# A change to a kernel

A Trainium2 kernel in Tile. Each change is traced through the code before it is run; then its result is given, and at the end why.

## The inputs

From the reference program:

~~~python
kernel_name = 'mk_adj_preln_d4_adj_256_0ea14e'
~~~

The reference program's inputs, by name, type and shape:

~~~text
x: float32 [64, 256, 256]
adj: int32 [64, 256, 256]
L0_gnn_Wq: float32 [256, 256]
L0_gnn_Wk: float32 [256, 256]
L0_gnn_Wv: float32 [256, 256]
L0_gnn_Wo: float32 [256, 256]
L0_gnn_bo: float32 [256]
L1_gnn_W: float32 [256, 256]
L1_gnn_a: float32 [512, 1]
L2_gnn_weight: float32 [3, 256, 256]
L2_gnn_w_ih: float32 [768, 256]
L2_gnn_w_hh: float32 [768, 256]
L2_gnn_b_ih: float32 [768]
L2_gnn_b_hh: float32 [768]
L3_gnn_W: float32 [256, 256]
L3_gnn_b: float32 [256]
L3_gnn_a: float32 [4, 128]
~~~

## The kernel

This version passes the check below.

~~~python
import math
from contextlib import ExitStack
import concourse.bass as bass
import concourse.tile as tile
from concourse import mybir
from concourse.masks import make_identity
from concourse._compat import with_exitstack
FP = mybir.dt.float32
I32 = mybir.dt.int32
AF = mybir.ActivationFunctionType
ALU = mybir.AluOpType
AX = mybir.AxisListType
P = 128
EPS = 1e-5
BIG = 3.0e38
FILL0 = -1.0e9
FILL = -9.0e15
ALPHA = 0.2
@with_exitstack
def tile_adj_preln_d4(
    ctx: ExitStack,
    tc: tile.TileContext,
    x: bass.AP,
    adj: bass.AP,
    wq: bass.AP,
    wk: bass.AP,
    wv: bass.AP,
    wo: bass.AP,
    bo: bass.AP,
    w1: bass.AP,
    a1: bass.AP,
    ggw: bass.AP,
    w_ih: bass.AP,
    w_hh: bass.AP,
    b_ih: bass.AP,
    b_hh: bass.AP,
    w3: bass.AP,
    b3: bass.AP,
    a3: bass.AP,
    out: bass.AP,
):
    nc = tc.nc
    B, N, D = x.shape
    NL = ggw.shape[0]
    H0, H3 = 8, a3.shape[0]
    D0, C3 = D // H0, D // H3
    assert N == 2 * P and D == 2 * P and B % 2 == 0 and H0 == 8 and H3 == 4
    T = 4
    N2 = 2 * N
    SCALE = 1.0 / math.sqrt(D0)
    const = ctx.enter_context(tc.tile_pool(name="const", bufs=1))
    io = ctx.enter_context(tc.tile_pool(name="io", bufs=4))
    psum = ctx.enter_context(tc.tile_pool(name="psum", bufs=4, space=bass.MemoryType.PSUM))
    def bank2(name):
        return psum.tile([P, 2, 512], FP, tag="ps", name=name)
    def flat(ap):
        return ap.rearrange("p a b -> p (a b)")
    mm = nc.tensor.matmul
    def loads(p):
        xt = io.tile([P, T, D], FP, tag="x", name=f"x_{p}")
        at = io.tile([P, T, N], I32, tag="adj", name=f"adj_{p}")
        nc.sync.dma_start(xt, x[2 * p : 2 * p + 2].rearrange("g (c p) d -> p (g c) d", p=P))
        nc.sync.dma_start(at, adj[2 * p : 2 * p + 2].rearrange("g (c p) d -> p (g c) d", p=P))
        return xt, at
    loaded = {0: loads(0)}
    ident = const.tile([P, P], FP, name="ident")
    make_identity(nc, ident)
    mhalf = const.tile([P, T], FP, name="mhalf")
    nc.vector.memset(mhalf, -0.5)
    def load_w(name, w):
        t = const.tile([P, w.shape[0] // P, w.shape[1]], FP, name=name)
        nc.sync.dma_start(t, w.rearrange("(k p) o -> p k o", p=P))
        return t
    wq_sb = load_w("wq_sb", wq)
    wk_sb = load_w("wk_sb", wk)
    wv_sb = load_w("wv_sb", wv)
    wo_sb = load_w("wo_sb", wo)
    gg_sb = const.tile([P, NL, 2, D], FP, name="gg_sb")
    for l in range(NL):
        nc.sync.dma_start(gg_sb[:, l], ggw[l].rearrange("(k p) o -> p k o", p=P))
    def row_bcast(dst, vec):
        n = vec.shape[0]
        nc.sync.dma_start(
            dst, bass.AP(tensor=vec.tensor, offset=vec.offset, ap=[[0, P], [1, n]])
        )
    bo_bc = const.tile([P, D], FP, name="bo_bc")
    row_bcast(bo_bc, bo)
    w1a = const.tile([P, 2, D + 1], FP, name="w1a")
    nc.sync.dma_start(w1a[:, :, 0:D], w1.rearrange("(k p) o -> p k o", p=P))
    wa1_bc = const.tile([P, 2, P], FP, name="wa1_bc")
    w3a = const.tile([P, 2, D + H3], FP, name="w3a")
    wdst_bc = const.tile([P, 2, H3, P], FP, name="wdst_bc")
    b3a_bc = const.tile([P, D + H3], FP, name="b3a_bc")
    row_bcast(b3a_bc[:, 0:D], b3)
    wihT = const.tile([P, 2, 3 * D], FP, name="wihT")
    whhT = const.tile([P, 2, 3 * D], FP, name="whhT")
    brz = const.tile([P, 4], FP, name="brz")
    bih_sb = const.tile([P, 6], FP, name="bih_sb")
    bhh_sb = const.tile([P, 6], FP, name="bhh_sb")
    nc.sync.dma_start(bih_sb, b_ih.rearrange("(k p) -> p k", p=P))
    nc.sync.dma_start(bhh_sb, b_hh.rearrange("(k p) -> p k", p=P))
    with tc.tile_pool(name="prep", bufs=1) as prep:
        def transposed(dst, src, rows):
            n = rows // P
            for k in range(2):
                for o in range(0, n, 4):
                    m = min(4, n - o)
                    ps = bank2(f"tw_{k}_{o}")
                    for i in range(m):
                        nc.tensor.transpose(
                            ps[:, 0, i * P : (i + 1) * P],
                            src[:, o + i, k * P : (k + 1) * P],
                            ident,
                        )
                    nc.vector.tensor_copy(dst[:, k, o * P : (o + m) * P], ps[:, 0, 0 : m * P])
        for w, wT, nm in ((w_ih, wihT, "wih_sb"), (w_hh, whhT, "whh_sb")):
            t = prep.tile([P, 6, D], FP, tag="wg", bufs=2, name=nm)
            nc.sync.dma_start(t, w.rearrange("(k p) d -> p k d", p=P))
            transposed(wT, t, 3 * D)
        nc.vector.tensor_add(brz, bih_sb[:, 0:4], bhh_sb[:, 0:4])
        nc.vector.tensor_scalar_mul(brz, brz, 0.5)
        w1T = prep.tile([P, 2, D], FP, name="w1T")
        transposed(w1T, w1a, D)
        a1_sb = prep.tile([P, 2, 2], FP, name="a1_sb")
        nc.sync.dma_start(a1_sb.rearrange("p w k -> p (w k)"), a1.rearrange("(c p) e -> p (c e)", p=P))
        for f in range(2):
            ps = bank2(f"wa_{f}")
            for k in range(2):
                mm(ps[:, 0, 0:2], w1T[:, k, f * P : (f + 1) * P], a1_sb[:, :, k], start=k == 0, stop=k == 1)
            wa = prep.tile([P, 2], FP, tag="wa", bufs=2, name=f"wa_sb_{f}")
            nc.vector.tensor_copy(wa, ps[:, 0, 0:2])
            nc.vector.tensor_copy(wa1_bc[:, f, :], wa[:, 0:1].to_broadcast([P, P]))
            nc.vector.tensor_copy(w1a[:, f, D : D + 1], wa[:, 1:2])
        w3_sb = prep.tile([P, 2, D], FP, name="w3_sb")
        nc.sync.dma_start(w3_sb, w3.rearrange("(k p) o -> p k o", p=P))
        transposed(w3a, w3_sb, D)
        blk = prep.tile([P, 2, 2, H3], FP, name="blk")
        nc.vector.memset(blk, 0.0)
        for h in range(H3):
            r0 = (h * C3) % P
            for w in range(2):
                nc.sync.dma_start(
                    blk[r0 : r0 + C3, h * C3 // P, w, h : h + 1],
                    a3[h : h + 1, w * C3 : (w + 1) * C3].rearrange("o c -> c o"),
                )
        for f in range(2):
            ps = bank2(f"w3s_{f}")
            for k in range(2):
                mm(
                    ps[:, 0, 0 : 2 * H3],
                    w3_sb[:, k, f * P : (f + 1) * P],
                    blk[:, k].rearrange("p w h -> p (w h)"),
                    start=k == 0,
                    stop=k == 1,
                )
            nc.vector.tensor_copy(w3a[:, f, D : D + H3], ps[:, 0, 0:H3])
            ws = prep.tile([P, H3], FP, tag="ws", bufs=2, name=f"ws_{f}")
            nc.vector.tensor_copy(ws, ps[:, 0, H3 : 2 * H3])
            nc.vector.tensor_copy(wdst_bc[:, f], ws.unsqueeze(2).to_broadcast([P, H3, P]))
        b3_sb = prep.tile([P, 2], FP, name="b3_sb")
        nc.sync.dma_start(b3_sb, b3.rearrange("(k p) -> p k", p=P))
        b3_w = prep.tile([P, 2, P], FP, name="b3_w")
        nc.vector.tensor_copy(b3_w, b3_sb.unsqueeze(2).to_broadcast([P, 2, P]))
        blk_s = prep.tile([P, 2, H3], FP, name="blk_s")
        nc.vector.tensor_add(blk_s, blk[:, :, 0, :], blk[:, :, 1, :])
        ps = bank2("b3s")
        for k in range(2):
            mm(ps[:, 0, 0:H3], b3_w[:, k, :], blk_s[:, k, :], start=k == 0, stop=k == 1)
        nc.vector.tensor_copy(b3a_bc[:, D : D + H3], ps[:, 0, 0:H3])
    work = ctx.enter_context(tc.tile_pool(name="work", bufs=2))
    small = ctx.enter_context(tc.tile_pool(name="small", bufs=4))
    def w4(name):
        return work.tile([P, T, D], FP, tag="w4", bufs=17, name=name)
    def w4T(name):
        return w4(name).rearrange("p (a b) d -> p a (b d)", a=2)
    def w8(name):
        return work.tile([P, H0, N], FP, tag="w8", bufs=4, name=name)
    def mask(name):
        return work.tile([P, T, N], FP, tag="mask", bufs=2, name=name)
    def norm_relu_T(xt, nm):
        st = small.tile([P, T, 6], FP, tag="st", name=f"st_{nm}")
        mv = small.tile([P, T, 2], FP, tag="mv", name=f"mv_{nm}")
        for t in range(T):
            nc.vector.bn_stats(st[:, t, :], xt[:, t, :])
        for t in range(T):
            nc.vector.bn_aggr(mv[:, t, :], st[:, t, :])
        rs = small.tile([P, T], FP, tag="rs", name=f"rs_{nm}")
        nc.gpsimd.tensor_scalar_add(rs, mv[:, :, 1], EPS)
        nc.gpsimd.tensor_tensor(rs, rs, mhalf, ALU.pow)
        xn = w4(f"xn_{nm}")
        for t in range(T):
            nc.vector.tensor_scalar(
                xn[:, t, :], xt[:, t, :], mv[:, t, 0:1], rs[:, t : t + 1], ALU.subtract, ALU.mult
            )
        yield
        ps = bank2(f"psn_{nm}")
        for k in range(2):
            for t in range(T):
                nc.tensor.transpose(ps[:, k, t * P : (t + 1) * P], xn[:, t, k * P : (k + 1) * P], ident)
        hT = work.tile([P, 2, N2], FP, tag="hT", bufs=4, name=f"hT_{nm}")
        nc.scalar.activation(hT, ps, AF.Relu)
        return hT
    def token_mm(rhs, hT, ps4):
        for t in range(T):
            for k in range(2):
                mm(ps4[t], hT[:, k, t * P : (t + 1) * P], rhs[:, k, :], start=k == 0, stop=k == 1)
    def token_ps(name):
        ps = bank2(name)
        v = ps.rearrange("p a (b d) -> p (a b) d", d=D)
        return v, [v[:, t, :] for t in range(T)]
    def exp_rows(e, n, zs, nm):
        mx = small.tile([P, n], FP, tag=f"mx{n}", name=f"mx_{nm}")
        nc.vector.tensor_reduce(mx, e, AX.X, ALU.max, negate=True)
        for i in range(n):
            nc.scalar.activation(
                e[:, i, :], e[:, i, :], AF.Exp, bias=mx[:, i : i + 1], accum_out=zs[:, i : i + 1]
            )
    def layer0(xt, at, p):
        mb0 = mask(f"mb0_{p}")
        nc.vector.tensor_scalar(mb0, at, 0.0, BIG, ALU.is_gt, ALU.mult)
        nc.gpsimd.tensor_scalar_add(mb0, mb0, FILL0)
        hT = yield from norm_relu_T(xt, f"0_{p}")
        nc.gpsimd.tensor_add(xt, xt, bo_bc.unsqueeze(1).to_broadcast([P, T, D]))
        yield
        qk = []
        for w, nm in ((wq_sb, "q"), (wk_sb, "k")):
            ps = bank2(f"ps{nm}_{p}")
            for o in range(2):
                for k in range(2):
                    mm(ps[:, o, :], w[:, k, o * P : (o + 1) * P], hT[:, k, :], start=k == 0, stop=k == 1)
            t = w4T(f"{nm}T_{p}")
            nc.scalar.copy(t, ps)
            qk.append(t)
        qT, kT = qk
        psv, psv4 = token_ps(f"psv_{p}")
        token_mm(wv_sb, hT, psv4)
        v = w4(f"v_{p}")
        nc.vector.tensor_copy(v, psv)
        yield
        ctxs = w4(f"ctxs_{p}")
        def scores(t):
            g = t // 2
            s = w8(f"s_{p}_{t}")
            for half in range(2):
                ps = bank2(f"pss_{p}_{t}_{half}")
                for cc in range(2):
                    for j in range(2):
                        r = (2 * half + j) * D0
                        mm(
                            ps[:, j, cc * N : (cc + 1) * N],
                            qT[r : r + D0, cc, t * P : (t + 1) * P],
                            kT[r : r + D0, cc, g * N : (g + 1) * N],
                            start=True,
                            stop=True,
                        )
                nc.vector.scalar_tensor_tensor(
                    s[:, 4 * half : 4 * half + 4, :],
                    ps.rearrange("p a (b d) -> p (a b) d", d=N),
                    SCALE,
                    mb0[:, t : t + 1, :].to_broadcast([P, 4, N]),
                    ALU.mult,
                    ALU.min,
                )
            zs = small.tile([P, H0], FP, tag="zs8", name=f"zs0_{p}_{t}")
            exp_rows(s, H0, zs, f"0_{p}_{t}")
            return s, zs
        def attend(t, s, zs):
            g = t // 2
            pT = w8(f"pT_{p}_{t}").rearrange("p h (c d) -> p h c d", c=2)
            for half in range(2):
                ps = bank2(f"pst_{p}_{t}_{half}")
                psr = ps.rearrange("p a (b d) -> p (a b) d", d=P)
                for i in range(4):
                    for c in range(2):
                        nc.tensor.transpose(
                            psr[:, 2 * i + c, :], s[:, 4 * half + i, c * P : (c + 1) * P], ident
                        )
                dst = pT[:, 4 * half : 4 * half + 4].rearrange("p h c d -> p (h c d)")
                if half:
                    nc.scalar.copy(dst, flat(ps))
                else:
                    nc.vector.tensor_copy(dst, flat(ps))
            rz = small.tile([P, H0], FP, tag="rz8", name=f"rz0_{p}_{t}")
            nc.vector.reciprocal(rz, zs)
            ps = bank2(f"psc_{p}_{t}")
            for i in range(H0):
                h = 4 * (i % 2) + i // 2
                for c in range(2):
                    mm(
                        ps[:, 0, h * D0 : (h + 1) * D0],
                        pT[:, i, c, :],
                        v[:, 2 * g + c, h * D0 : (h + 1) * D0],
                        start=c == 0,
                        stop=c == 1,
                    )
            nc.vector.tensor_tensor(
                ctxs[:, t, :].rearrange("p (c h d) -> p c h d", c=2, d=D0),
                ps[:, 0, 0:D].rearrange("p (c h d) -> p c h d", c=2, d=D0),
                rz.rearrange("p (h c) -> p c h", c=2).unsqueeze(3).to_broadcast([P, 2, 4, D0]),
                ALU.mult,
            )
        before = None
        for t in range(T):
            now = (t, *scores(t))
            yield
            if before is not None:
                attend(*before)
                yield
            before = now
        attend(*before)
        yield
        ps = bank2(f"psct_{p}")
        for k in range(2):
            for t in range(T):
                nc.tensor.transpose(ps[:, k, t * P : (t + 1) * P], ctxs[:, t, k * P : (k + 1) * P], ident)
        cT = w4T(f"cT_{p}")
        nc.scalar.copy(cT, ps)
        yield
        pso, pso4 = token_ps(f"pso_{p}")
        token_mm(wo_sb, cT, pso4)
        nc.vector.tensor_add(xt, pso, xt)
        yield
    def layer1(xt, at, p):
        m1 = w4(f"m1_{p}")
        nc.vector.tensor_scalar(m1, at, 0.0, None, ALU.is_gt)
        yield
        ps, ps4 = token_ps(f"psm_{p}")
        for g in range(2):
            for cj in range(2):
                for ci in range(2):
                    nc.tensor.transpose(
                        ps4[2 * g + cj][:, ci * P : (ci + 1) * P],
                        m1[:, 2 * g + ci, cj * P : (cj + 1) * P],
                        ident,
                    )
        mb1 = mask(f"mb1_{p}")
        nc.vector.tensor_scalar(mb1, ps, BIG, FILL, ALU.mult, ALU.add)
        hT = yield from norm_relu_T(xt, f"1_{p}")
        yield
        psf = bank2(f"psf_{p}")
        for k in range(2):
            mm(psf[:, 0, :], wa1_bc[:, k, :], hT[:, k, :], start=k == 0, stop=k == 1)
        wh = w4(f"wh_{p}")
        f2 = small.tile([P, T], FP, tag="f2", name=f"f2_{p}")
        for g in range(2):
            ps = bank2(f"psw_{p}_{g}")
            for c in range(2):
                t = 2 * g + c
                for k in range(2):
                    mm(ps[:, c, 0 : D + 1], hT[:, k, t * P : (t + 1) * P], w1a[:, k, :], start=k == 0, stop=k == 1)
            nc.vector.tensor_copy(f2[:, 2 * g : 2 * g + 2].unsqueeze(2), ps[:, :, D : D + 1])
            nc.scalar.copy(wh[:, 2 * g : 2 * g + 2, :], ps[:, :, 0:D])
        e = w4(f"e1_{p}")
        for g in range(2):
            nc.vector.tensor_tensor(
                e[:, 2 * g : 2 * g + 2, :],
                psf[:, 0:1, g * N : (g + 1) * N].to_broadcast([P, 2, N]),
                f2[:, 2 * g : 2 * g + 2].unsqueeze(2).to_broadcast([P, 2, N]),
                ALU.add,
            )
        nc.vector.scalar_tensor_tensor(e, e, ALPHA, e, ALU.mult, ALU.max)
        nc.vector.tensor_tensor(e, e, mb1, ALU.min)
        zs = small.tile([P, T], FP, tag="zs4", name=f"zs1_{p}")
        exp_rows(e, T, zs, f"1_{p}")
        rz = small.tile([P, T], FP, tag="rz4", name=f"rz1_{p}")
        nc.vector.reciprocal(rz, zs)
        nc.vector.tensor_tensor(wh, wh, rz.unsqueeze(2).to_broadcast([P, T, D]), ALU.mult)
        yield
        ps, ps4 = token_ps(f"psh_{p}")
        for t in range(T):
            g, ci = divmod(t, 2)
            for cj in range(2):
                mm(
                    ps4[t],
                    e[:, 2 * g + cj, ci * P : (ci + 1) * P],
                    wh[:, 2 * g + cj, :],
                    start=cj == 0,
                    stop=cj == 1,
                )
        ex = w4(f"ex_{p}")
        nc.vector.tensor_scalar_min(ex, ps, 0.0)
        nc.scalar.activation(ex, ex, AF.Exp)
        nc.vector.scalar_tensor_tensor(ex, ex, -1.0, xt, ALU.add, ALU.add)
        nc.vector.scalar_tensor_tensor(xt, ps, 0.0, ex, ALU.max, ALU.add)
        yield
    def layer2(xt, at, p):
        am = mask(f"am_{p}")
        nc.vector.tensor_scalar(am, at, 0.0, None, ALU.not_equal)
        hT = yield from norm_relu_T(xt, f"2_{p}")
        yield
        for l in range(NL):
            nm = f"{p}_{l}"
            psm, psm4 = token_ps(f"psgm_{nm}")
            token_mm(gg_sb[:, l], hT, psm4)
            m = w4(f"m_{nm}")
            nc.scalar.copy(m, psm)
            yield
            psa = bank2(f"psa_{nm}")
            for o in range(2):
                for g in range(2):
                    for c in range(2):
                        mm(
                            psa[:, o, g * N : (g + 1) * N],
                            m[:, 2 * g + c, o * P : (o + 1) * P],
                            am[:, 2 * g + c, :],
                            start=c == 0,
                            stop=c == 1,
                        )
            aT = w4T(f"aT_{nm}")
            nc.scalar.copy(aT, psa)
            yield
            def gate(terms, o0, name):
                ps = bank2(f"{name}_{nm}")
                for o in range(2):
                    c0 = (o0 + o) * P
                    n = 0
                    for w, src in terms:
                        for k in range(2):
                            mm(
                                ps[:, o, :],
                                w[:, k, c0 : c0 + P],
                                src[:, k, :],
                                start=n == 0,
                                stop=n == 2 * len(terms) - 1,
                            )
                            n += 1
                return ps
            both = ((whhT, hT), (wihT, aT))
            def sigmoid(o0, name):
                ps = gate(both, o0, f"ps{name}")
                s = w4T(f"{name}_{nm}")
                for o in range(2):
                    nc.scalar.activation(
                        s[:, o, :], ps[:, o, :], AF.Tanh, bias=brz[:, o0 + o : o0 + o + 1], scale=0.5
                    )
                nc.vector.tensor_scalar(s, s, 0.5, 0.5, ALU.mult, ALU.add)
                return s
            r = sigmoid(0, "r")
            pshn = gate(((whhT, hT),), 4, "pshn")
            hn = w4T(f"hn_{nm}")
            for o in range(2):
                nc.vector.scalar_tensor_tensor(
                    hn[:, o, :], pshn[:, o, :], bhh_sb[:, 4 + o : 5 + o], r[:, o, :], ALU.add, ALU.mult
                )
            psin = gate(((wihT, aT),), 4, "psin")
            nc.vector.tensor_add(hn, psin, hn)
            for o in range(2):
                nc.scalar.activation(hn[:, o, :], hn[:, o, :], AF.Tanh, bias=bih_sb[:, 4 + o : 5 + o])
            yield
            z = sigmoid(2, "z")
            hnew = work.tile([P, 2, N2], FP, tag="hT", bufs=4, name=f"hg_{nm}")
            nc.gpsimd.tensor_sub(hnew, hT, hn)
            nc.vector.tensor_mul(hnew, hnew, z)
            nc.vector.tensor_add(hnew, hnew, hn)
            hT = hnew
            yield
        ps, ps4 = token_ps(f"psx_{p}")
        for t in range(T):
            for k in range(2):
                nc.tensor.transpose(ps4[t][:, k * P : (k + 1) * P], hT[:, k, t * P : (t + 1) * P], ident)
        nc.vector.tensor_add(xt, ps, xt)
        yield
    def layer3(xt, at, p):
        mb3 = mask(f"mb3_{p}")
        nc.vector.tensor_scalar(mb3, at, 1.0, BIG, ALU.is_equal, ALU.mult)
        nc.gpsimd.tensor_scalar_add(mb3, mb3, FILL)
        hT = yield from norm_relu_T(xt, f"3_{p}")
        yield
        f = work.tile([P, T, D + H3], FP, tag="f3", bufs=1, name=f"f3_{p}")
        for g in range(2):
            ps = bank2(f"psf3_{p}_{g}")
            for c in range(2):
                t = 2 * g + c
                for k in range(2):
                    mm(ps[:, c, 0 : D + H3], hT[:, k, t * P : (t + 1) * P], w3a[:, k, :], start=k == 0, stop=k == 1)
            nc.vector.tensor_tensor(
                f[:, 2 * g : 2 * g + 2, :],
                ps[:, :, 0 : D + H3],
                b3a_bc.unsqueeze(1).to_broadcast([P, 2, D + H3]),
                ALU.add,
            )
        sd = w8(f"sd_{p}").rearrange("p (h g) d -> p h (g d)", h=H3)
        for half in range(2):
            ps = bank2(f"pssd_{p}_{half}")
            for j in range(2):
                for k in range(2):
                    mm(ps[:, j, :], wdst_bc[:, k, 2 * half + j, :], hT[:, k, :], start=k == 0, stop=k == 1)
            nc.scalar.copy(sd[:, 2 * half : 2 * half + 2, :], ps)
        yield
        def scores(t):
            g = t // 2
            e = w4(f"e3_{p}_{t}")
            nc.vector.tensor_tensor(
                e,
                sd[:, :, g * N : (g + 1) * N],
                f[:, t, D : D + H3].unsqueeze(2).to_broadcast([P, H3, N]),
                ALU.add,
            )
            nc.vector.scalar_tensor_tensor(e, e, ALPHA, e, ALU.mult, ALU.max)
            nc.vector.tensor_tensor(e, e, mb3[:, t : t + 1, :].to_broadcast([P, H3, N]), ALU.min)
            zs = small.tile([P, H3], FP, tag="zs4", name=f"zs3_{p}_{t}")
            exp_rows(e, H3, zs, f"3_{p}_{t}")
            return e, zs
        def attend(t, e, zs):
            g = t // 2
            ps = bank2(f"pst3_{p}_{t}")
            psr = ps.rearrange("p a (b d) -> p (a b) d", d=P)
            for h in range(H3):
                for c in range(2):
                    nc.tensor.transpose(psr[:, 2 * h + c, :], e[:, h, c * P : (c + 1) * P], ident)
            eT = w4(f"eT_{p}_{t}").rearrange("p h (c d) -> p (h c) d", c=2)
            nc.scalar.copy(eT, psr)
            rz = small.tile([P, H3], FP, tag="rz4", name=f"rz3_{p}_{t}")
            nc.vector.reciprocal(rz, zs)
            pso = bank2(f"pso3_{p}_{t}")
            for h in range(H3):
                for c in range(2):
                    mm(
                        pso[:, 0, h * C3 : (h + 1) * C3],
                        eT[:, 2 * h + c, :],
                        f[:, 2 * g + c, h * C3 : (h + 1) * C3],
                        start=c == 0,
                        stop=c == 1,
                    )
            o = small.tile([P, D], FP, tag="o3", bufs=2, name=f"o3_{p}_{t}")
            nc.vector.tensor_tensor(
                o.rearrange("p (h d) -> p h d", d=C3),
                pso[:, 0, 0:D].rearrange("p (h d) -> p h d", d=C3),
                rz.unsqueeze(2).to_broadcast([P, H3, C3]),
                ALU.mult,
            )
            nc.gpsimd.tensor_add(xt[:, t, :], o, xt[:, t, :])
        before = None
        for t in range(T):
            now = (t, *scores(t))
            yield
            if before is not None:
                attend(*before)
                yield
            before = now
        attend(*before)
        nc.sync.dma_start(out[2 * p : 2 * p + 2].rearrange("g (c p) d -> p (g c) d", p=P), xt)
        yield
    def pair(p):
        xt, at = loaded.pop(p)
        if p + 1 < B // 2:
            loaded[p + 1] = loads(p + 1)
        for layer in (layer0, layer1, layer2, layer3):
            yield from layer(xt, at, p)
    LEAD, UNDER_WAY = 7, 3
    active, p = [], 0
    while active or p < B // 2:
        if p < B // 2 and (not active or (len(active) < UNDER_WAY and active[-1][1] >= LEAD)):
            active.append([pair(p), 0])
            p += 1
        for item in list(active):
            try:
                next(item[0])
                item[1] += 1
            except StopIteration:
                active.remove(item)
_INS = [
    "x", "adj", "L0_gnn_Wq", "L0_gnn_Wk", "L0_gnn_Wv", "L0_gnn_Wo", "L0_gnn_bo", "L1_gnn_W", "L1_gnn_a",
    "L2_gnn_weight", "L2_gnn_w_ih", "L2_gnn_w_hh", "L2_gnn_b_ih", "L2_gnn_b_hh",
    "L3_gnn_W", "L3_gnn_b", "L3_gnn_a",
]
def kernel(**inputs):
    import numpy as _np
    import concourse.bacc as _bacc
    import concourse.tile as _tile
    from concourse import mybir as _mybir
    from concourse.bass_utils import run_bass_kernel_spmd as _run
    nc = _bacc.Bacc("TRN2", target_bir_lowering=False, num_devices=1)
    arrays, args = {}, []
    for name in _INS:
        a = _np.ascontiguousarray(inputs[name])
        arrays[f"in_{name}_dram"] = a
        args.append(
            nc.dram_tensor(f"in_{name}_dram", a.shape, _mybir.dt.from_np(a.dtype), kind="ExternalInput").ap()
        )
    shape = arrays["in_x_dram"].shape
    args.append(nc.dram_tensor("out_0_dram", shape, FP, kind="ExternalOutput").ap())
    with _tile.TileContext(nc) as tc:
        tile_adj_preln_d4(tc, *args)
    r = _run(nc, [arrays], core_ids=[0])
    return r.results[0]["out_0_dram"]
~~~

## The check

Each version is built for the chip and then run in the instruction-level simulator with its race detector on. The run must end, and the outputs must be finite and agree with the reference within bounds. A version can fail by a data race, a semaphore race, a deadlock, NaN or inf, wrong values, a read of memory that it has not written, or a refusal by the build. The simulator fills memory that was never written with NaN and refuses most reads of bytes that still belong to an earlier tile. Tile gives a tile its slot at its first write; tiles of one tag take their slots in the order in which the code first writes them, while other ready work may be reordered; a deadlock over slots is found when the kernel is built. The race detector takes semaphore waits and drains, with what follows from them, as order. Queue order serves between TensorE's matmuls and transposes, except in the row-tile case below; on another engine it does not order a compute instruction's write after an earlier compute instruction's read, whatever the distance. It also counts as data races, when nothing orders them, two engines on one PSUM bank and 32-partition quadrant, reads included; two matmuls from different row tiles of one tiling mode into one bank and quadrant; and two Pool instructions in which different Q7 cores both read or both write the same 16 partitions, the cores being counted from each operand's start partition. A wait on an engine's compute instruction covers its earlier compute instructions. Most reads of SBUF or PSUM bytes last written under another tensor's name are refused, padding included.

## Change 1, to the kernel above

~~~diff
--- before.py
+++ after.py
@@ -170,13 +170,13 @@
     work = ctx.enter_context(tc.tile_pool(name="work", bufs=2))
     small = ctx.enter_context(tc.tile_pool(name="small", bufs=4))
     def w4(name):
-        return work.tile([P, T, D], FP, tag="w4", bufs=17, name=name)
+        return work.tile([P, T, D], FP, tag="w4", bufs=16, name=name)
     def w4T(name):
         return w4(name).rearrange("p (a b) d -> p a (b d)", a=2)
     def w8(name):
         return work.tile([P, H0, N], FP, tag="w8", bufs=4, name=name)
     def mask(name):
-        return work.tile([P, T, N], FP, tag="mask", bufs=2, name=name)
+        return work.tile([P, T, N], FP, tag="mask", bufs=3, name=name)
     def norm_relu_T(xt, nm):
         st = small.tile([P, T, 6], FP, tag="st", name=f"st_{nm}")
         mv = small.tile([P, T, 2], FP, tag="mv", name=f"mv_{nm}")
@@ -547,7 +547,7 @@
             loaded[p + 1] = loads(p + 1)
         for layer in (layer0, layer1, layer2, layer3):
             yield from layer(xt, at, p)
-    LEAD, UNDER_WAY = 7, 3
+    LEAD, UNDER_WAY = 13, 3
     active, p = [], 0
     while active or p < B // 2:
         if p < B // 2 and (not active or (len(active) < UNDER_WAY and active[-1][1] >= LEAD)):
~~~

### Trace

1. Hunks in order. (a) `w4` goes from `bufs=17` to `bufs=16`; the slot is [128, 4, 256] fp32, 4096 B per partition, used for xn, qT, kT, v, ctxs, cT, m1, wh, e, ex, m, aT, r, hn, z, e3 and eT. (b) `mask` goes from 2 to 3 slots, also 4096 B, for mb0, mb1, am and mb3. (c) `LEAD` goes from 7 to 13, so a new pair starts when the newest has made 13 steps; this reorders the emission of all pooled tags and of the PSUM tag `ps`.

2. Space: 17 + 2 = 19 slots before, 16 + 3 = 19 after, both 77,824 B. No shape changes and no operand is new.

3. Number the steps between yields for one pair.
   - Layer 0: 1 mask and xn; 2 hT; 3 q, k, v; 4 scores0; 5 scores1; 6 attend0; 7 scores2; 8 attend1; 9 scores3; 10 attend2; 11 attend3; 12 cT; 13 output add.
   - Layer 1: 14 m1; 15 mb1 and xn; 16 hT; 17 wh and e; 18 ex.
   - Layer 2: 19 am and xn; 20 hT; four steps per `l`; then psx.
   - Layer 3 starts at S = 22 + 4·NL and ends at S+10.

   NL is 3, the first dimension of `L2_gnn_weight`. The first three pairs run 13 steps apart: pair 0 at 14 meets pair 1 at 1, and pair 0 at 27 meets pair 1 at 14 and pair 2 at 1.

4. Can 16 w4 slots run dry? Per pair in code order: step 3 holds qT, kT, v (3). Step 6 adds ctxs (4), since `qT` and `kT` are read up to step 9. Steps 10 to 12 hold 2. Step 18 holds wh, e, ex (3). The gate steps hold aT, r, hn, then aT, hn, z (3). Layer 3 holds two e3 plus one eT (3). Three pairs need at most 4 + 4 + 4 = 12, below 16, whatever the offsets.

5. Masks: mb0 lives over steps 1 to 9, mb1 over 15 to 17, am from 19 to the last `psa`, mb3 from S to S+8. The ranges of one pair do not overlap, so a pair holds at most one. `len(active) < UNDER_WAY` caps pairs at three, so three slots suffice.

6. Does the new offset strain w8, with 4 slots? Layer 0 peaks at s, s, pT (3) in steps 6, 8 and 10 and is confined to 4 to 11; `sd` lives from S+2 to S+8. Offsets are at least 13, so two layer 0 spans (8 steps) cannot meet, nor two sd spans (7 steps). With NL = 3, S = 34: pair 0 at 36 writes sd while pair 2 at 10 holds s2, s3, pT2, which is 3 + 1 = 4, exactly full. Pair 3 starts only after pair 0 leaves, and the sum is again at most 3 + 1.

7. Other tags. hT holds one, or two at `hnew`. At offset 13, pair 0 at 28 (2), pair 1 at 15 (0) and pair 2 at 2 (1) give 3 of 4; pair 0 at 29, pair 1 at 16 and pair 2 at 3 give at most 3. `f3` with `bufs=1` lives from S+2 to S+10, nine steps, less than 13. x and adj need three active pairs plus one prefetch, 4 of 4. zs8 and zs4 hold a few scores each within 4 slots.

8. PSUM: no `bank2` tile crosses a yield; step 17 holds psf plus one psw, and layer 3 attend holds two. Four slots of two banks cover all eight banks.

9. Can reordering still lock up? The earliest unfinished instruction in code order competes only with earlier tiles of its tag, and the counts above leave it a slot. So there is always something that can go.

10. Could the new overlap race? Every dependency is between named tiles, for which Tile emits the waits, except between TensorE's matmuls and transposes, where queue order serves (the row-tile case apart). Score matmuls put row tiles j = 0 and 1 in `ps[:, j, ...]`, separate banks; the two `cc` writes in a bank share one row tile. The Trainium skill forbids different row tiles in one bank at once, and reuse of a slot waits for the vector read that releases it.

11. Values: each pair runs the same arithmetic on its own tiles; pairs share only constants. Forecast: a pass. The riskiest place is w8 at 4 of 4 when pair 0's sd meets pair 2's attend; it closes on `tag="w8", bufs=4` with layer 0 spans that cannot overlap.

Verdict before the run: it passes the check (chance of passing: 93 in 100).

### Result

The version passed the check.

## Why change 1 passed

A near version deadlocked:

~~~text
DeadlockException: Deadlock detected!
Tile x_4_2402 (needed by I-2404, InstDMACopy from kernel.py::62) is waiting for a slot of tag 'x' of pool 'io' (bufs=4); all of that tag's slots are held by x_0_64, x_1_228, x_2_551, x_3_1027.
Tile adj_4_2403 (needed by I-2405, InstDMACopy from kernel.py::63) is waiting for a slot of tag 'adj' of pool 'io' (bufs=4); all of that tag's slots are held by adj_0_65, adj_1_229, adj_2_552, adj_3_1028.
Tile mb1_1_1214 (needed by I-1215, InstTensorScalarPtr from kernel.py::337) is waiting for a slot of tag 'mask' of pool 'work' (bufs=2); all of that tag's slots are held by am_0_879, mb0_2_1031.
[cut]
~~~

From that version to this one:

~~~diff
--- before.py
+++ after.py
@@ -171,5 +171,5 @@
     small = ctx.enter_context(tc.tile_pool(name="small", bufs=4))
     def w4(name):
-        return work.tile([P, T, D], FP, tag="w4", bufs=17, name=name)
+        return work.tile([P, T, D], FP, tag="w4", bufs=16, name=name)
     def w4T(name):
         return w4(name).rearrange("p (a b) d -> p a (b d)", a=2)
@@ -177,5 +177,5 @@
         return work.tile([P, H0, N], FP, tag="w8", bufs=4, name=name)
     def mask(name):
-        return work.tile([P, T, N], FP, tag="mask", bufs=2, name=name)
+        return work.tile([P, T, N], FP, tag="mask", bufs=3, name=name)
     def norm_relu_T(xt, nm):
         st = small.tile([P, T, 6], FP, tag="st", name=f"st_{nm}")
@@ -548,5 +548,5 @@
         for layer in (layer0, layer1, layer2, layer3):
             yield from layer(xt, at, p)
-    LEAD, UNDER_WAY = 10, 3
+    LEAD, UNDER_WAY = 13, 3
     active, p = [], 0
     while active or p < B // 2:
~~~

The easiest place to break is the `mask` tag. One pair holds a mask over steps 1 to 9 (`mb0`), 15 to 17 (`mb1`), 19 to the last `psa` (`am`), and in layer 3 (`mb3`). The ranges are disjoint, so a pair needs one slot at a time. `UNDER_WAY` is 3, so `bufs=3` covers every offset, by the code alone.

The near version had `bufs=2` with `LEAD` 10. There pair 1 at step 15 meets pair 0 at 25 and pair 2 at 5, which matches the message: `mb1_1` waits while `am_0` and `mb0_2` hold both slots. `mb0_2` is needed until pair 2's step 9, later in code order. Likely, pair 1's later tiles (such as `psh` and `ex`, first written after `e` was limited by `mb1`) then stand ahead of tiles pair 0 needs to finish with `am` and pair 2 with `mb0`, since tiles of one tag are first written in code order. The rest of the cycle is cut. `x_4` and `adj_4` likely wait only because pair 0 never ends.

The original kernel also has two masks and three pairs, but with `LEAD` 7 a third mask is first wanted for `mb0_2`, at pair 1's step 8. `mb0_1` is last read at pair 1's step 9, before pair 2's scores need `mb0_2`. `mb1_1`, wanted at pair 1's step 15, meets pair 2 at step 8; `mb0_2` is last read one step later, before pair 1's step 17 reads `mb1_1`. `LEAD` 13 with two masks: not run.

On a chip. No chip run of this version is shown, and a pass in the simulator leaves that open.

The trace in hindsight. Step 8 overcounts in one place: in layer 3's `attend`, `pso` is computed from `eT`, whose copy is the last read of `ps`, so that step holds one PSUM tile at a time, not two; the slip is harmless. Step 5 decided it: one mask per pair, three pairs, three slots. The near message names exactly that tag. Step 9 supplies the general argument, that the earliest unfinished instruction always finds a slot. Step 11 names w8 as the riskiest place; its count of 3 + 1 = 4 stands, but the demonstrated break was in `mask`. The hT figures in step 7, with pair 0 at 28 and 29, hold with NL = 3. The pass settles that the tags suffice for the tested shape; it does not show what other values of NL would do.

To carry over. When the offset between interleaved pairs or a tag's slots change, count for each tag the tiles live at once across all active pairs, in code order, and check the tag has that many slots.
